# Layer-2 weight and G-column preparation moved into the last group of the main loop, with the w2 partition redrawn and the w0 buffers reused

A Trainium2 kernel in raw Bass, reviewed for correctness before it was run.

## The reference

~~~python
import numpy as np
import jax
import jax.numpy as jnp
def _softmax(x, axis=-1):
    return jax.nn.softmax(x, axis=axis)
def _gelu(x):
    return jax.nn.gelu(x, approximate=True)
def _silu(x):
    return jax.nn.silu(x)
def _sigmoid(x):
    return jax.nn.sigmoid(x)
def _layernorm(x, axis=-1, eps=1e-05):
    m = jnp.mean(x, axis=axis, keepdims=True)
    v = jnp.var(x, axis=axis, keepdims=True)
    return (x - m) / jnp.sqrt(v + eps)
def _scatter_add(tgt, idx, src, axis=0):
    return tgt.at[idx].add(src)
def _segment_sum(src, seg, n):
    return jax.ops.segment_sum(src, seg, n)
kernel_name = 'mk_rec_standalone_d1_rec_r8_11a73a'
def setup_inputs(seed: int=0):
    np.random.seed(seed)
    _w = jnp.asarray
    def _rec_inputs():
        import jax
        import jax.numpy as jnp
        _rk = jax.random.key(seed)
        r_x = -0.000611745 + 1.00059 * jax.random.normal(jax.random.fold_in(_rk, 1), (512, 39, 16), jnp.float32)
        return r_x
    r_x = _rec_inputs()
    def _L0_rec_setup():
        import jax, jax.numpy as jnp
        import numpy as np
        F0 = 39
        CIN_SIZES = [128, 128, 128]
        B, D = (512, 16)
        def _cin_forward(x, weights, biases):
            x0 = x
            xk = x
            fields = [F0] + CIN_SIZES
            outs = []
            for idx, s in enumerate(CIN_SIZES):
                fk = fields[idx]
                w = weights[idx].reshape(F0, fk, s)
                out = jnp.einsum('bid,bjd,ijs->bsd', x0, xk, w) + biases[idx][None, :, None]
                outs.append(out)
                xk = out
            res = jnp.concatenate(outs[1:], axis=1)
            return jnp.sum(res, axis=-1)
        key = jax.random.key(seed)
        ks = jax.random.split(key, 7)
        fields = [F0] + CIN_SIZES
        inp = {'x': jax.random.normal(ks[0], (B, F0, D), dtype=jnp.float32)}
        for i, s in enumerate(CIN_SIZES):
            m = fields[i] * F0
            inp[f'w{i}'] = jax.random.normal(ks[1 + 2 * i], (m, s), dtype=jnp.float32) * (2.0 / (m + s)) ** 0.5
            inp[f'b{i}'] = jax.random.normal(ks[2 + 2 * i], (s,), dtype=jnp.float32) * 0.02
        return inp
    _L0_rec_all = _L0_rec_setup()
    _L0_rec_in = {k: v for k, v in _L0_rec_all.items() if k in ('w0', 'b0', 'w1', 'b1', 'w2', 'b2')}
    del _L0_rec_all
    return {'r_x': r_x, 'L0_rec_w0': _L0_rec_in['w0'], 'L0_rec_b0': _L0_rec_in['b0'], 'L0_rec_w1': _L0_rec_in['w1'], 'L0_rec_b1': _L0_rec_in['b1'], 'L0_rec_w2': _L0_rec_in['w2'], 'L0_rec_b2': _L0_rec_in['b2']}
def reference(r_x, L0_rec_w0, L0_rec_b0, L0_rec_w1, L0_rec_b1, L0_rec_w2, L0_rec_b2):
    import jax
    import jax.numpy as jnp
    def _L0_rec_ref(x, w0, b0, w1, b1, w2, b2):
        import jax, jax.numpy as jnp
        import numpy as np
        F0 = 39
        CIN_SIZES = [128, 128, 128]
        B, D = (512, 16)
        def _cin_forward(x, weights, biases):
            x0 = x
            xk = x
            fields = [F0] + CIN_SIZES
            outs = []
            for idx, s in enumerate(CIN_SIZES):
                fk = fields[idx]
                w = weights[idx].reshape(F0, fk, s)
                out = jnp.einsum('bid,bjd,ijs->bsd', x0, xk, w) + biases[idx][None, :, None]
                outs.append(out)
                xk = out
            res = jnp.concatenate(outs[1:], axis=1)
            return jnp.sum(res, axis=-1)
        return _cin_forward(x, [w0, w1, w2], [b0, b1, b2])
    y = _L0_rec_ref(r_x, L0_rec_w0, L0_rec_b0, L0_rec_w1, L0_rec_b1, L0_rec_w2, L0_rec_b2)
    return y
_drawn_inputs = setup_inputs
def setup_inputs(seed=0):
    import zlib
    import numpy as np
    out = dict(_drawn_inputs(seed))
    spreads = {}
    factors = {'L0_rec_b0': 3.951}
    for name, (base, spread) in spreads.items():
        noise = np.random.default_rng([zlib.crc32(name.encode()), seed]).standard_normal(out[name].shape)
        drawn = base * np.exp(spread * noise) if base else spread * noise
        out[name] = jnp.asarray(drawn.astype(out[name].dtype))
    for name, factor in factors.items():
        out[name] = (out[name] * factor).astype(out[name].dtype)
    return out
~~~

## The kernel before

This version passed the check below.

~~~python
import concourse.bass as bass
from concourse import mybir
from contextlib import ExitStack
B, F, D, S = 512, 39, 16, 128
P = 128
N = B * D
NT = N // P
TG = 4
NG = NT // TG
GN = TG * P
BT = P // D
BG = TG * BT
PG = 2
SHIFTS = F // 2 + 1
SC = P // F
NCH = -(-SHIFTS // SC)
ROWS = [F * min(SC, SHIFTS - SC * c) for c in range(NCH)]
R = F * SC
XB = [(0, 4), (4, NCH)]
QI = 4
NQ = -(-F // QI)
WIDE = [min(QI, F - QI * k) for k in range(NQ)]
GQ = TG * NQ
VQ = [1, 3, 6, 8]
SQ = [0, 2, 4, 5, 7, 9]
NV, NS = len(VQ), len(SQ)
VOPS = QI * NV
ACC, SUM, RAW = 0, QI, 2 * QI
BIAS = RAW + WIDE[SQ[-1]]
SLOTS = BIAS + 1
ADDS = NS - 3
FOLD = 3
GC = F + 1
RING = 3
VBODY, SBODY = NV * TG * PG, NS * TG * PG
PAIRS_U, ROUND_U, SPLIT_U, LAYER0_U, SPACE = -3, 0, 3, 8, 4
def chunk_steps(u0):
    return {(u0 + SPACE * c) % GQ: (c, 1 if u0 + SPACE * c >= 0 else 2) for c in range(NCH)}
def early(u0):
    return [c for c in range(NCH) if u0 + SPACE * c < 0]
H0_ROUND_AT, H0_SPLIT_AT = 34, 36
FOLD_AT = [3, 6, 8]
INTO_G_AT = 1
COPY_G_AT = 4
BLOCKS_AT = 3
SUM_AT = [4, 5, 7]
HB = B // 2
HG = NG // 2
W2S = NCH * GN // 512
GR = 8
LATE = [1, 12]
LATE_COPY = [4, 15]
LATE_FOLD = [1, 3, 5]
W2_ROUND_AT = {4: 0, 8: 1, 9: 2}
W2_SPLIT_AT = {9: 0}
def last_use(index, ring, body):
    bank = index % ring
    same = [j for j in range(index) if j % ring == bank]
    return same[-1] if same else max(j for j in range(body) if j % ring == bank) - body
def build(nc, xt2, xn, w0p, w0q, w1, w2, b0, b1, b2, mask, ident, out):
    f32 = mybir.dt.float32
    f32r = mybir.dt.float32r
    ALU = mybir.AluOpType
    ACT = mybir.ActivationFunctionType
    AX = mybir.AxisListType
    ctx = ExitStack()
    with ctx:
        def sb(name, shape, dt=f32):
            return ctx.enter_context(nc.sbuf_tensor(name, shape, dt))
        def pb(name):
            return ctx.enter_context(nc.psum_tensor(name, [P, 512], f32))
        def sem(name):
            return ctx.enter_context(nc.semaphore(name))
        w0h = sb("w0h", [R, NCH, S], f32r)
        w0l = sb("w0l", [R, NCH, S], f32r)
        wh = sb("wh", [P, F * S], f32r)
        wl = sb("wl", [P, F * S], f32r)
        xa = [sb(f"xa{p}", [R, GN]) for p in range(2)]
        xb = sb("xb", [P, NCH, GN])
        xg = [sb(f"xg{p}", [P, TG, F]) for p in range(2)]
        xs = [sb(f"xs{p}", [P, TG, 2, F]) for p in range(2)]
        zf = [sb(f"zf{p}", [R, GN]) for p in range(2)]
        zh = [sb(f"zh{p}", [P, GN], f32r) for p in range(2)]
        zl = [sb(f"zl{p}", [P, GN], f32r) for p in range(2)]
        h0h = [sb(f"h0h{p}", [P, GN], f32r) for p in range(2)]
        h0l = [sb(f"h0l{p}", [P, GN], f32r) for p in range(2)]
        prod = sb("prod", [P, NS - 1, QI * S])
        slots = [sb(f"slots{p}", [P, SLOTS, S]) for p in range(2)]
        h1 = sb("h1", [P, S])
        h1h = sb("h1h", [P, S], f32r)
        h1l = sb("h1l", [P, S], f32r)
        xblk = [sb(f"xblk{p}", [P, 2, GC, BT], f32r) for p in range(2)]
        gg = [sb(f"gg{p}", [P, GC, BG]) for p in range(2)]
        G = sb("G", [P, NG, GC, BG])
        b0c = sb("b0c", [P, 1])
        b2c = sb("b2c", [P, 1])
        b2d = sb("b2d", [P, 1])
        msk = sb("msk", [P, BT])
        idn = sb("idn", [P, P])
        one = sb("one", [P, 1])
        def staged(rows, g, n):
            return G[0:rows, g:g - (-n // (GC * BG)), :, :].rearrange("p g c b -> p (g c b)")[:, 0:n]
        w0a, w0b, w0f = (staged(R, g, NCH * S).rearrange("p (c s) -> p c s", c=NCH) for g in range(3))
        w1f = staged(P, NG + (-F * S // (GC * BG)), F * S)
        w2f = xb[:, :, :].rearrange("p c n -> p (c n)")
        y1s, y2s = (s[:, :, :].rearrange("p c s -> p (c s)")[:, 0:B] for s in slots)
        osb = prod
        gh = [b[:, n * HB:(n + 1) * HB] for b in (h0h[0], *zh, h0h[1]) for n in range(2)]
        gl = [b[:, n * HB:(n + 1) * HB] for b in (h0l[0], *zl, h0l[1]) for n in range(2)]
        bankv = [pb(f"bankv{n}") for n in range(RING)]
        banks = [pb(f"banks{n}") for n in range(RING)]
        bankh = pb("bankh")
        bankg = pb("bankg")
        s_const = sem("const_loaded")
        s_w0in = sem("w0_loaded")
        s_w1in = [sem(f"w1_loaded{k}") for k in range(0, NQ, 2)]
        s_w2in = [sem(f"w2_loaded{n}") for n in range(2)]
        s_x = [sem(f"x_loaded{p}") for p in range(2)]
        s_xp = [sem(f"x_pairs_loaded{n}") for n in range(len(XB))]
        s_w0 = sem("w0_split")
        s_wh = sem("w_rounded")
        s_wl = sem("w_split")
        s_wv = sem("w2_rounded_by_vector")
        s_b2 = sem("b2_scaled")
        s_z = sem("pairs_made")
        s_zh = sem("pairs_rounded")
        s_zl = sem("pairs_split")
        s_l0 = sem("pairs_used")
        s_h0h = sem("h0_rounded")
        s_h0l = sem("h0_split")
        s_t = sem("quad_ready")
        s_v = sem("products_added")
        s_s = sem("quad_multiplied")
        s_q = sem("products_summed")
        s_f = sem("tile_folded")
        s_xs = sem("x_split")
        s_xk = sem("blocks_ready")
        s_mk = sem("constants_ready")
        s_g = sem("g_ready")
        s_ge = sem("g_copied")
        s_gs = [sem(f"g_stored{p}") for p in range(2)]
        s_gh = sem("g_rounded")
        s_gl = sem("g_split")
        s_gp = sem("g_split_by_gpsimd")
        s_gu = sem("g_used")
        s_yc = sem("y_halves_copied")
        s_yt = sem("y_turned")
        s_yo = sem("y_copied")
        s_out = sem("y_stored")
        block = ctx.enter_context(nc.Block())
        def bodies(eng, body):
            body(0, True, False)
            with eng.Fori(1, NG // PG - 1) as r:
                body(r, False, False)
            body(NG // PG - 1, False, True)
        def turns(r):
            for p in range(PG):
                for q in range(TG):
                    g = r * PG + p
                    yield g, p, q, g * TG + q, p * TG + q
        def columns(k):
            return slice(QI * S * k, QI * S * k + S * WIDE[k])
        def w2_staged(k):
            c = columns(k)
            c0 = c.start if k < W2S else c.start - W2S * 512
            return w2f[:, c0:c0 + c.stop - c.start]
        def half(ap):
            return ap.rearrange("p (g b) -> p g b", b=BG)
        def by_gpsimd(m):
            return m >= F and m % 6 == 0
        def earlier_by_gpsimd(m):
            return sum(by_gpsimd(n) for n in range(m))
        def w1_pair(k):
            return slice(QI * S * k, columns(min(k + 1, NQ - 1)).stop)
        @block.sync
        def _(sp):
            def load_pairs(col, p, n):
                x0 = xt2[0:F, bass.ds(col, GN)]
                lo, hi = XB[n]
                for s in range(SC):
                    if n == 0:
                        sp.dma_start(xa[p][s * F:(s + 1) * F, :], x0).then_inc(s_xp[n], 16)
                    m = min(hi, -(-(SHIFTS - s) // SC)) - lo
                    sp.dma_start(xb[s * F:(s + 1) * F, lo:lo + m, :],
                                 bass.AP(x0.tensor, x0.offset + (s + SC * lo) * N, [[N, F], [SC * N, m], [1, GN]])
                                 ).then_inc(s_xp[n], 16)
            def load_columns(tile, p):
                sp.dma_start(xg[p][:, :, :], xn[:, bass.ds(tile, TG), :]).then_inc(s_x[p], 16)
            load_pairs(0, 0, 0)
            load_pairs(0, 0, 1)
            load_columns(0, 0)
            for n, (lo, hi) in enumerate(XB):
                sp.wait_ge(s_z, hi)
                load_pairs(GN, 1, n)
            load_columns(TG, 1)
            def body(r, first, last):
                for p in range(PG):
                    g = r * PG + p
                    col, tile, before = (v if isinstance(v, int) else sp.snap(v)
                                         for v in ((g + 2) * GN, (g + 1) * TG, g - 1))
                    if not (first and p == 0):
                        if first:
                            sp.wait_ge(s_wl, NQ)
                        sp.wait_ge(s_ge, g * TG)
                        sp.dma_start(G[:, bass.ds(before, 1), :, :], gg[1 - p][:, :, :]).then_inc(s_gs[1 - p], 16)
                        if not (last and p == PG - 1):
                            load_columns(tile, 1 - p)
                    if not last:
                        for n, (lo, hi) in enumerate(XB):
                            sp.wait_ge(s_z, (g + 1) * NCH + hi)
                            load_pairs(col, p, n)
                    elif p == 0:
                        sp.wait_ge(s_z, NG * NCH)
                        sp.dma_start(w2f[:, 0:W2S * 512], w2[:, 0:W2S * 512]).then_inc(s_w2in[0], 16)
            bodies(sp, body)
            sp.wait_ge(s_wl, NQ + NQ - W2S)
            sp.dma_start(w2f[:, 0:F * S - W2S * 512], w2[:, W2S * 512:F * S]).then_inc(s_w2in[1], 16)
            sp.wait_ge(s_ge, NT)
            sp.dma_start(G[:, NG - 1:NG, :, :], gg[(NG - 1) % 2][:, :, :]).then_inc(s_gs[(NG - 1) % 2], 16)
            for bt in range(B // P):
                sp.wait_ge(s_yo, bt + 1)
                sp.dma_start(out[bt * P:(bt + 1) * P, :], osb[:, bt, 0:2 * S]).then_inc(s_out, 16)
            sp.wait_ge(s_out, 16 * (B // P))
        @block.scalar
        def _(act):
            act.dma_start(w0a, w0p).then_inc(s_w0in, 16)
            act.dma_start(w0b, w0q).then_inc(s_w0in, 16)
            act.dma_start(b0c[:, :], b0).then_inc(s_const, 16)
            act.dma_start(b2c[:, :], b2).then_inc(s_const, 16)
            for p in range(2):
                act.dma_start(slots[p][:, BIAS, :], b1.partition_broadcast(P)).then_inc(s_const, 16)
            act.dma_start(msk[:, :], mask).then_inc(s_const, 16)
            act.dma_start(idn[:, :], ident).then_inc(s_const, 16)
            for k in range(0, NQ, 2):
                act.dma_start(w1f[:, w1_pair(k)], w1[:, w1_pair(k)]).then_inc(s_w1in[k // 2], 16)
            def round_pairs(g, c, p):
                e = (p + c) % 2
                act.wait_ge(s_z, g * NCH + (c + 1))
                if not (isinstance(g, int) and g == 0 and c < 2):
                    act.wait_ge(s_l0, g * NCH + (c - 1))
                nc.scalar.activation(zh[e][0:ROWS[c], :], zf[e][0:ROWS[c], :], ACT.Copy).then_inc(s_zh, 1)
            def round_h0(g, p):
                act.wait_ge(s_l0, (g + 1) * NCH)
                nc.scalar.activation(h0h[p][:, :], bankh[:, :], ACT.Identity,
                                     bias=b0c[:, 0:1]).then_inc(s_h0h, 1)
            def copy_g(t, ti):
                q, p = ti % TG, ti // TG % 2
                act.wait_ge(s_g, t + 1)
                nc.scalar.activation(gg[p][:, :, q * BT:(q + 1) * BT],
                                     bankg[:, 0:GC * BT].rearrange("p (c b) -> p c b", b=BT),
                                     ACT.Copy).then_inc(s_ge, 1)
            def round_w1(k):
                act.wait_ge(s_w1in[k // 2], 16)
                nc.scalar.activation(wh[:, columns(k)], w1f[:, columns(k)], ACT.Copy).then_inc(s_wh, 1)
            act.wait_ge(s_mk, 3)
            nc.scalar.activation(b2d[:, :], one[:, :], ACT.Identity).then_inc(s_b2, 1)
            act.wait_ge(s_w0, 1)
            nc.scalar.activation(w0h[:, :, :], w0f, ACT.Copy).then_inc(s_w0, 1)
            for c in range(NCH):
                round_pairs(0, c, 0)
                if c >= NCH - 3:
                    round_w1(c - (NCH - 3))
            act.wait_ge(s_const, 16 * 6)
            round_h0(0, 0)
            for k in range(3, NQ):
                round_w1(k)
            for c in early(ROUND_U):
                round_pairs(1, c, 1)
            act.wait_ge(s_b2, 1)
            nc.scalar.mul(b2d[:, :], b2c[:, :], float(D)).then_inc(s_b2, 1)
            def round_w2(k):
                act.wait_ge(s_t, NG * GQ - NQ + k + 1)
                act.wait_ge(s_w2in[k >= W2S], 16)
                nc.scalar.activation(wh[:, columns(k)], w2_staged(k), ACT.Copy).then_inc(s_wh, 1)
            def body(r, first, last):
                for g, p, q, t, ti in turns(r):
                    if q == 0:
                        act.wait_ge(s_x[p], (r + 1) * 16)
                    for k in range(NQ):
                        u = q * NQ + k
                        if k in SQ:
                            n = SQ.index(k)
                            act.wait_ge(s_t, g * GQ + (u + 1))
                            if n == 0 and not (first and ti == 0):
                                act.wait_ge(s_v, t * VOPS + (QI - VOPS))
                            elif n < NS - 1 and not (first and ti == 0):
                                act.wait_ge(s_q, t * ADDS + (max(n - 1, 1) - ADDS))
                            elif n == NS - 1 and not (first and ti < 2):
                                act.wait_ge(s_f, t * FOLD + (1 - 2 * FOLD))
                            bank = banks[(ti * NS + n) % RING]
                            for m in range(WIDE[k]):
                                i = QI * k + m
                                to = prod[:, n, m * S:(m + 1) * S] if n < NS - 1 else slots[ti % 2][:, RAW + m, :]
                                a = nc.scalar.activation(to, bank[:, m * S:(m + 1) * S], ACT.Copy,
                                                         scale=xg[p][:, q, i:i + 1])
                            a.then_inc(s_s, 1)
                        c, ahead = chunk_steps(ROUND_U).get(u, (0, 0))
                        if ahead and not (last and p + ahead >= PG):
                            round_pairs(g + ahead, c, (p + ahead) % 2)
                        if u == H0_ROUND_AT and not (last and p == PG - 1):
                            round_h0(g + 1, 1 - p)
                        if last and ti == TG * PG - 1 and W2_ROUND_AT.get(k, 1) % 2 == 0:
                            round_w2(W2_ROUND_AT[k])
                        if k == COPY_G_AT and not (first and ti < 2):
                            if q == 2 and not first:
                                act.wait_ge(s_gs[p], r * 16)
                            copy_g(t - 2, (ti - 2) % (TG * PG))
            bodies(act, body)
            for h in range(2):
                act.wait_ge(s_gs[0], 16 * (h + 1) * HG // 2)
                act.wait_ge(s_gs[1], 16 * (h + 1) * HG // 2)
                for i in range(F):
                    m = h * F + i
                    if h == 0 and i % (2 * QI) == QI and i // QI + 3 < NQ:
                        round_w2(i // QI + 3)
                    if m >= GR:
                        act.wait_ge(s_gu, m - GR + 1)
                    nc.scalar.activation(half(gh[m % GR]), G[:, h * HG:(h + 1) * HG, i, :],
                                         ACT.Copy).then_inc(s_gh, 1)
                    if h == 0 and i in LATE_COPY:
                        t = NT - 2 + LATE_COPY.index(i)
                        copy_g(t, t % (TG * PG))
                    if h == 1 and i == 4:
                        act.wait_ge(s_b2, 2)
                        act.wait_ge(s_gu, F)
                        act.wait_ge(s_f, NT * FOLD)
                        nc.scalar.activation(half(y1s), G[:, :, F, :], ACT.Copy).then_inc(s_yc, 1)
                        nc.scalar.activation(y2s[:, 0:HB], bankv[0][:, 0:HB], ACT.Identity,
                                             bias=b2d[:, 0:1]).then_inc(s_yc, 1)
            act.wait_ge(s_gu, 2 * F)
            nc.scalar.activation(y2s[:, HB:B], bankv[1][:, 0:HB], ACT.Identity,
                                 bias=b2d[:, 0:1]).then_inc(s_yc, 1)
        @block.vector
        def _(dve):
            def pairs(g, c, p):
                e = (p + c) % 2
                for n, (lo, hi) in enumerate(XB):
                    if c == lo:
                        dve.wait_ge(s_xp[n], (g + 1) * 16 * SC * (2 - n))
                if not (isinstance(g, int) and g == 0 and c < 2):
                    dve.wait_ge(s_zl, g * NCH + (c - 1))
                nc.vector.tensor_tensor(zf[e][0:ROWS[c], :], xa[p][0:ROWS[c], :], xb[0:ROWS[c], c, :],
                                        ALU.mult).then_inc(s_z, 1)
            def split_first(c):
                dve.wait_ge(s_zh, c + 1)
                nc.vector.tensor_tensor(zl[c % 2][0:ROWS[c], :], zf[c % 2][0:ROWS[c], :],
                                        zh[c % 2][0:ROWS[c], :].bitcast(f32), ALU.subtract).then_inc(s_zl, 1)
            def split_h0(g, p):
                dve.wait_ge(s_h0h, g + 1)
                nc.vector.scalar_tensor_tensor(out=h0l[p][:, :], in0=bankh[:, :], scalar=b0c[:, 0:1],
                                               in1=h0h[p][:, :].bitcast(f32), op0=ALU.add,
                                               op1=ALU.subtract).then_inc(s_h0l, 1)
            def fold(t, a, step):
                if step == 0:
                    dve.wait_ge(s_s, (t + 1) * NS)
                    dve.wait_ge(s_q, (t + 1) * ADDS)
                    dve.wait_ge(s_v, (t + 1) * VOPS)
                    if not (isinstance(t, int) and t == 0):
                        dve.wait_ge(s_f, t * FOLD)
                    nc.vector.tensor_reduce(h1[:, :], slots[a][:, :, :].rearrange("p c s -> p s c"),
                                            AX.X, ALU.add).then_inc(s_f, 1)
                elif step == 1:
                    dve.wait_ge(s_f, t * FOLD + 1)
                    if not (isinstance(t, int) and t == 0):
                        dve.wait_ge(s_g, t)
                    nc.vector.tensor_copy(h1h[:, :], h1[:, :]).then_inc(s_f, 1)
                else:
                    dve.wait_ge(s_f, t * FOLD + 2)
                    nc.vector.tensor_tensor(h1l[:, :], h1[:, :], h1h[:, :].bitcast(f32),
                                            ALU.subtract).then_inc(s_f, 1)
            dve.wait_ge(s_w0in, 32)
            nc.vector.tensor_tensor(w0f, w0a, w0b, ALU.add).then_inc(s_w0, 1)
            for c in range(NCH):
                pairs(0, c, 0)
                if c >= 1:
                    split_first(c - 1)
            split_first(NCH - 1)
            for k in range(NQ):
                dve.wait_ge(s_wh, k + 1)
                nc.vector.tensor_tensor(wl[:, columns(k)], w1f[:, columns(k)], wh[:, columns(k)].bitcast(f32),
                                        ALU.subtract).then_inc(s_wl, 1)
                if k == 0:
                    dve.wait_ge(s_const, 16 * 6)
                    split_h0(0, 0)
            for c in early(PAIRS_U):
                pairs(1, c, 1)
            def round_w2(k):
                dve.wait_ge(s_t, NG * GQ - NQ + k + 1)
                dve.wait_ge(s_w2in[k >= W2S], 16)
                nc.vector.tensor_copy(wh[:, columns(k)], w2_staged(k)).then_inc(s_wv, 1)
            def body(r, first, last):
                for g, p, q, t, ti in turns(r):
                    a = ti % 2
                    if q == 0:
                        dve.wait_ge(s_x[p], (r + 1) * 16)
                    for k in range(NQ):
                        u = q * NQ + k
                        if k in VQ:
                            n = VQ.index(k)
                            dve.wait_ge(s_t, g * GQ + (u + 1))
                            if n == 0:
                                dve.wait_ge(s_s, t * NS + 1)
                            for m in range(QI):
                                i = QI * k + m
                                if n:
                                    dve.wait_ge(s_v, t * VOPS + (QI * (n - 1) + m + 1))
                                part = slots[a][:, ACC + m, :]
                                nc.vector.scalar_tensor_tensor(
                                    out=part, in0=bankv[(ti * NV + n) % RING][:, m * S:(m + 1) * S],
                                    scalar=xg[p][:, q, i:i + 1],
                                    in1=part if n else prod[:, 0, m * S:(m + 1) * S],
                                    op0=ALU.mult, op1=ALU.add).then_inc(s_v, 1)
                        c, ahead = chunk_steps(PAIRS_U).get(u, (0, 0))
                        if ahead and not (last and p + ahead >= PG):
                            pairs(g + ahead, c, (p + ahead) % 2)
                        if u == H0_SPLIT_AT and not (last and p == PG - 1):
                            split_h0(g + 1, 1 - p)
                        if last and ti == TG * PG - 1 and W2_ROUND_AT.get(k, 0) % 2:
                            round_w2(W2_ROUND_AT[k])
                        if k in FOLD_AT and not (first and ti == 0):
                            fold(t - 1, 1 - a, FOLD_AT.index(k))
            bodies(dve, body)
            for h in range(2):
                for i in range(F):
                    m = h * F + i
                    if h == 0 and i % (2 * QI) == 0 and i // QI + 3 < NQ:
                        round_w2(i // QI + 3)
                    if not by_gpsimd(m):
                        dve.wait_ge(s_gh, m + 1)
                        nc.vector.tensor_tensor(half(gl[m % GR]), G[:, h * HG:(h + 1) * HG, i, :],
                                                half(gh[m % GR]).bitcast(f32), ALU.subtract).then_inc(s_gl, 1)
                    if h == 0 and i in LATE_FOLD:
                        fold(NT - 1, (NT - 1) % 2, LATE_FOLD.index(i))
            for bt in range(B // P):
                dve.wait_ge(s_yt, bt + 1)
                nc.vector.tensor_copy(osb[:, bt, 0:2 * S], banks[bt % 2][:, 0:2 * S]).then_inc(s_yo, 1)
        @block.gpsimd
        def _(pool):
            for p in range(2):
                nc.gpsimd.memset(xblk[p][:, :, :, :].bitcast(f32), 0.0).then_inc(s_mk, 1)
            nc.gpsimd.memset(one[:, :], 1.0).then_inc(s_mk, 1)
            pool.wait_ge(s_w0, 2)
            nc.gpsimd.tensor_tensor(w0l[:, :, :], w0f, w0h[:, :, :].bitcast(f32), ALU.subtract).then_inc(s_w0, 1)
            pool.wait_ge(s_mk, 3)
            pool.wait_ge(s_const, 16 * 6)
            for p in range(2):
                nc.gpsimd.tensor_copy(xblk[p][:, 0, F, :], msk[:, :]).then_inc(s_mk, 1)
            def split_pairs(g, c, p):
                e = (p + c) % 2
                pool.wait_ge(s_zh, g * NCH + (c + 1))
                nc.gpsimd.tensor_tensor(zl[e][0:ROWS[c], :], zf[e][0:ROWS[c], :],
                                        zh[e][0:ROWS[c], :].bitcast(f32), ALU.subtract).then_inc(s_zl, 1)
            for c in early(SPLIT_U):
                split_pairs(1, c, 1)
            def split_w2(k):
                if k % 2:
                    pool.wait_ge(s_wv, k // 2 + 1)
                else:
                    pool.wait_ge(s_wh, NQ + k // 2 + 1)
                nc.gpsimd.tensor_tensor(wl[:, columns(k)], w2_staged(k), wh[:, columns(k)].bitcast(f32),
                                        ALU.subtract).then_inc(s_wl, 1)
            def body(r, first, last):
                for g, p, q, t, ti in turns(r):
                    a = ti % 2
                    sums = slots[a][:, SUM:SUM + QI, :].rearrange("p c s -> p (c s)")
                    if q == 0:
                        pool.wait_ge(s_x[p], (r + 1) * 16)
                        nc.gpsimd.tensor_tensor(xs[p][:, :, 0, :].bitcast(f32r), xg[p][:, :, :],
                                                one[:, :].unsqueeze(2).broadcast_to([P, TG, F]),
                                                ALU.mult).then_inc(s_xs, 1)
                        pool.wait_ge(s_xs, 2 * g + 1)
                        nc.gpsimd.tensor_tensor(xs[p][:, :, 1, :], xg[p][:, :, :], xs[p][:, :, 0, :],
                                                ALU.subtract).then_inc(s_xs, 1)
                        pool.wait_ge(s_xs, 2 * g + 2)
                    for k in range(NQ):
                        u = q * NQ + k
                        if k in SUM_AT:
                            n = SUM_AT.index(k) + 2
                            pool.wait_ge(s_s, t * NS + (n + 1))
                            if n == 2:
                                if not (first and ti < 2):
                                    pool.wait_ge(s_f, t * FOLD + (1 - 2 * FOLD))
                                nc.gpsimd.tensor_tensor(sums, prod[:, 1, :], prod[:, 2, :],
                                                        ALU.add).then_inc(s_q, 1)
                            else:
                                pool.wait_ge(s_q, t * ADDS + (n - 2))
                                nc.gpsimd.tensor_tensor(sums, sums, prod[:, n, :], ALU.add).then_inc(s_q, 1)
                        c, ahead = chunk_steps(SPLIT_U).get(u, (0, 0))
                        if ahead and not (last and p + ahead >= PG):
                            split_pairs(g + ahead, c, (p + ahead) % 2)
                        if last and ti == TG * PG - 1 and k in W2_SPLIT_AT:
                            split_w2(W2_SPLIT_AT[k])
                        if k == BLOCKS_AT:
                            if first and ti < 2:
                                pool.wait_ge(s_mk, 5)
                            else:
                                pool.wait_ge(s_g, t - 1)
                            nc.gpsimd.tensor_tensor(
                                xblk[a][:, :, 0:F, :], xs[p][:, q, :, :].unsqueeze(3).broadcast_to([P, 2, F, BT]),
                                msk[:, :].unsqueeze(1).unsqueeze(1).broadcast_to([P, 2, F, BT]),
                                ALU.mult).then_inc(s_xk, 1)
            bodies(pool, body)
            for k in range(NQ):
                if k not in W2_SPLIT_AT.values():
                    split_w2(k)
            for m in range(F, 2 * F):
                if by_gpsimd(m):
                    pool.wait_ge(s_gh, m + 1)
                    nc.gpsimd.tensor_tensor(half(gl[m % GR]), G[:, HG:NG, m - F, :],
                                            half(gh[m % GR]).bitcast(f32), ALU.subtract).then_inc(s_gp, 1)
        @block.tensor
        def _(pe):
            def product(o, ah, al, bh, bl, start=True, stop=True):
                nc.tensor.matmul(o, ah, bh, start=start, stop=False)
                nc.tensor.matmul(o, ah, bl, start=False, stop=False)
                return nc.tensor.matmul(o, al, bh, start=False, stop=stop)
            def layer0(g, c, p):
                n, e = ROWS[c], (p + c) % 2
                pe.wait_ge(s_zl, g * NCH + (c + 1))
                product(bankh[:, :], w0h[0:n, c, :], w0l[0:n, c, :], zh[e][0:n, :], zl[e][0:n, :],
                        start=(c == 0), stop=(c == NCH - 1)).then_inc(s_l0, 1)
            def into_g(t, a):
                pe.wait_ge(s_f, (t + 1) * FOLD)
                pe.wait_ge(s_xk, t + 1)
                if not (isinstance(t, int) and t == 0):
                    pe.wait_ge(s_ge, t)
                product(bankg[:, 0:GC * BT], h1h[:, :], h1l[:, :],
                        xblk[a][:, 0, :, :].rearrange("p c b -> p (c b)"),
                        xblk[a][:, 1, :, :].rearrange("p c b -> p (c b)")).then_inc(s_g, 1)
            pe.wait_ge(s_w0, 3)
            for c in range(NCH):
                layer0(0, c, 0)
            def body(r, first, last):
                for g, p, q, t, ti in turns(r):
                    for k in range(NQ):
                        u = q * NQ + k
                        if u == 0:
                            pe.wait_ge(s_h0l, g + 1)
                        if first and ti == 0:
                            pe.wait_ge(s_wl, k + 1)
                        if k in VQ:
                            index = ti * NV + VQ.index(k)
                            before = last_use(index, RING, VBODY)
                            if not (first and before < 0):
                                pe.wait_ge(s_v, t * VOPS + QI * (before + 1 - ti * NV))
                            bank = bankv[index % RING]
                        else:
                            index = ti * NS + SQ.index(k)
                            before = last_use(index, RING, SBODY)
                            if not (first and before < 0):
                                pe.wait_ge(s_s, t * NS + (before + 1 - ti * NS))
                            bank = banks[index % RING]
                        columns_q = slice(q * P, (q + 1) * P)
                        product(bank[:, 0:S * WIDE[k]], h0h[p][:, columns_q], h0l[p][:, columns_q],
                                wh[:, columns(k)], wl[:, columns(k)]).then_inc(s_t, 1)
                        c, ahead = chunk_steps(LAYER0_U).get(u, (0, 0))
                        if ahead and not (last and p + ahead >= PG):
                            if c == 0:
                                pe.wait_ge(s_h0l, g + 1)
                            layer0(g + ahead, c, (p + ahead) % 2)
                        if k == INTO_G_AT and not (first and ti < 2):
                            into_g(t - 2, ti % 2)
            bodies(pe, body)
            for h in range(2):
                for i in range(F):
                    m = h * F + i
                    if h == 0 and i % QI == 0:
                        pe.wait_ge(s_wl, NQ + i // QI + 1)
                    if by_gpsimd(m):
                        pe.wait_ge(s_gp, earlier_by_gpsimd(m) + 1)
                    else:
                        pe.wait_ge(s_gl, m - earlier_by_gpsimd(m) + 1)
                    product(bankv[h][:, 0:HB], wh[:, i * S:(i + 1) * S], wl[:, i * S:(i + 1) * S],
                            gh[m % GR], gl[m % GR], start=(i == 0), stop=(i == F - 1)).then_inc(s_gu, 1)
                    if h == 0 and i in LATE:
                        t = NT - 2 + LATE.index(i)
                        into_g(t, t % 2)
            for bt in range(B // P):
                if bt == 0:
                    pe.wait_ge(s_yc, 2)
                if bt * P == HB:
                    pe.wait_ge(s_yc, 3)
                if bt >= 2:
                    pe.wait_ge(s_yo, bt - 1)
                nc.tensor.transpose(banks[bt % 2][:, 0:S], y1s[:, bt * P:(bt + 1) * P], idn[:, :])
                nc.tensor.transpose(banks[bt % 2][:, S:2 * S], y2s[:, bt * P:(bt + 1) * P],
                                    idn[:, :]).then_inc(s_yt, 1)
def kernel(r_x, L0_rec_w0, L0_rec_b0, L0_rec_w1, L0_rec_b1, L0_rec_w2, L0_rec_b2):
    import numpy as np
    import concourse.bacc as bacc
    from concourse.bass_utils import run_bass_kernel_spmd
    x = np.asarray(r_x)
    xt = x.transpose(1, 0, 2).reshape(F, N)
    w0 = np.asarray(L0_rec_w0).reshape(F, F, S)
    w0p = np.zeros((R, NCH, S), w0.dtype)
    w0q = np.zeros((R, NCH, S), w0.dtype)
    i = np.arange(F)
    for k in range(SHIFTS):
        c, r = divmod(k, SC)
        w0p[r * F:(r + 1) * F, c] = w0[i, (i + k) % F]
        if k:
            w0q[r * F:(r + 1) * F, c] = w0[(i + k) % F, i]
    arrays = {
        "xt2": np.concatenate([xt, xt[:SC * NCH]], axis=0),
        "xn": x.reshape(NT, BT, F, D).transpose(1, 3, 0, 2).reshape(P, NT, F),
        "w0p": w0p,
        "w0q": w0q,
        "w1": np.asarray(L0_rec_w1).reshape(F, S, S).transpose(1, 0, 2).reshape(S, F * S),
        "w2": np.asarray(L0_rec_w2).reshape(F, S, S).transpose(1, 0, 2).reshape(S, F * S),
        "b0": np.asarray(L0_rec_b0).reshape(S, 1),
        "b1": np.asarray(L0_rec_b1).reshape(S),
        "b2": np.asarray(L0_rec_b2).reshape(S, 1),
        "mask": np.kron(np.eye(BT, dtype=np.float32), np.ones((D, 1), np.float32)),
        "ident": np.eye(P, dtype=np.float32),
    }
    nc = bacc.Bacc("TRN2", target_bir_lowering=False, num_devices=1)
    ins, args = {}, []
    for name, a in arrays.items():
        ins[f"in_{name}"] = np.ascontiguousarray(a)
        args.append(nc.dram_tensor(f"in_{name}", a.shape, mybir.dt.from_np(a.dtype), kind="ExternalInput").ap())
    args.append(nc.dram_tensor("out_y", (B, 2 * S), mybir.dt.float32, kind="ExternalOutput").ap())
    build(nc, *args)
    r = run_bass_kernel_spmd(nc, [ins], core_ids=[0])
    return r.results[0]["out_y"]
~~~

## The change

The change shortens the stretch between the main loop and the final layer. The first two parts of w2 are rounded and split into the `w0h`/`w0l` buffers, which are free once layer 0 has ended. The first six G columns are rounded and split during the last group, in buffers that group does not use. A new partition `W2P` of the 39 field blocks keeps each part inside one destination and sets the staging and refill points, so TensorE can begin the last layer with operands already prepared.

~~~diff
--- before.py
+++ after.py
@@ -45,15 +45,22 @@
 BLOCKS_AT = 3
 SUM_AT = [4, 5, 7]
 HB = B // 2
 HG = NG // 2
-W2S = NCH * GN // 512
+W2P = [0, QI, NCH] + list(range(NCH + QI, F, QI)) + [F]
+W2N = len(W2P) - 1
+W2E = 2
+W2S = max(k for k in range(W2N) if S * W2P[k] <= NCH * GN)
+W2F = min(k for k in range(W2N) if W2P[k] >= F - W2P[W2S])
 GR = 8
 LATE = [1, 12]
 LATE_COPY = [4, 15]
 LATE_FOLD = [1, 3, 5]
-W2_ROUND_AT = {4: 0, 8: 1, 9: 2}
-W2_SPLIT_AT = {9: 0}
+W2_ROUND_U = {8: 0, 13: 1, 37: 3, 38: 2}
+W2_SPLIT_U = {13: 0, 17: 1}
+G_ROUND_U = {0: 0, 1: 1, 4: 2, 5: 3, 12: 4, 16: 5}
+G_SPLIT_U = {5: 0, 6: 1, 9: 2, 10: 3, 17: 4, 21: 5}
+W2_ROUND_I = {6: 4, 9: 5, 14: 6, 17: 7, 22: 8, 25: 9}
 def last_use(index, ring, body):
     bank = index % ring
     same = [j for j in range(index) if j % ring == bank]
     return same[-1] if same else max(j for j in range(body) if j % ring == bank) - body
@@ -70,10 +77,10 @@
         def pb(name):
             return ctx.enter_context(nc.psum_tensor(name, [P, 512], f32))
         def sem(name):
             return ctx.enter_context(nc.semaphore(name))
-        w0h = sb("w0h", [R, NCH, S], f32r)
-        w0l = sb("w0l", [R, NCH, S], f32r)
+        w0h = sb("w0h", [P, NCH, S], f32r)
+        w0l = sb("w0l", [P, NCH, S], f32r)
         wh = sb("wh", [P, F * S], f32r)
         wl = sb("wl", [P, F * S], f32r)
         xa = [sb(f"xa{p}", [R, GN]) for p in range(2)]
         xb = sb("xb", [P, NCH, GN])
@@ -160,11 +167,17 @@
                     yield g, p, q, g * TG + q, p * TG + q
         def columns(k):
             return slice(QI * S * k, QI * S * k + S * WIDE[k])
         def w2_staged(k):
-            c = columns(k)
-            c0 = c.start if k < W2S else c.start - W2S * 512
-            return w2f[:, c0:c0 + c.stop - c.start]
+            lo, hi = (S * (i - (k >= W2S) * W2P[W2S]) for i in W2P[k:k + 2])
+            return w2f[:, lo:hi]
+        def w2_split(k):
+            c = slice(S * W2P[k], S * W2P[k + 1])
+            if k < W2E:
+                return tuple(w[:, :, :].rearrange("p c s -> p (c s)")[:, c] for w in (w0h, w0l))
+            return wh[:, c], wl[:, c]
+        def last_quad(k):
+            return (NT - 1) * NQ + (W2P[k + 1] - 1) // QI + 1
         def half(ap):
             return ap.rearrange("p (g b) -> p g b", b=BG)
         def by_gpsimd(m):
             return m >= F and m % 6 == 0
@@ -210,12 +223,12 @@
                             sp.wait_ge(s_z, (g + 1) * NCH + hi)
                             load_pairs(col, p, n)
                     elif p == 0:
                         sp.wait_ge(s_z, NG * NCH)
-                        sp.dma_start(w2f[:, 0:W2S * 512], w2[:, 0:W2S * 512]).then_inc(s_w2in[0], 16)
+                        sp.dma_start(w2f[:, 0:S * W2P[W2S]], w2[:, 0:S * W2P[W2S]]).then_inc(s_w2in[0], 16)
             bodies(sp, body)
-            sp.wait_ge(s_wl, NQ + NQ - W2S)
-            sp.dma_start(w2f[:, 0:F * S - W2S * 512], w2[:, W2S * 512:F * S]).then_inc(s_w2in[1], 16)
+            sp.wait_ge(s_wl, NQ + W2F)
+            sp.dma_start(w2f[:, 0:S * (F - W2P[W2S])], w2[:, S * W2P[W2S]:S * F]).then_inc(s_w2in[1], 16)
             sp.wait_ge(s_ge, NT)
             sp.dma_start(G[:, NG - 1:NG, :, :], gg[(NG - 1) % 2][:, :, :]).then_inc(s_gs[(NG - 1) % 2], 16)
             for bt in range(B // P):
                 sp.wait_ge(s_yo, bt + 1)
@@ -254,9 +267,9 @@
                 nc.scalar.activation(wh[:, columns(k)], w1f[:, columns(k)], ACT.Copy).then_inc(s_wh, 1)
             act.wait_ge(s_mk, 3)
             nc.scalar.activation(b2d[:, :], one[:, :], ACT.Identity).then_inc(s_b2, 1)
             act.wait_ge(s_w0, 1)
-            nc.scalar.activation(w0h[:, :, :], w0f, ACT.Copy).then_inc(s_w0, 1)
+            nc.scalar.activation(w0h[0:R, :, :], w0f, ACT.Copy).then_inc(s_w0, 1)
             for c in range(NCH):
                 round_pairs(0, c, 0)
                 if c >= NCH - 3:
                     round_w1(c - (NCH - 3))
@@ -268,11 +281,23 @@
                 round_pairs(1, c, 1)
             act.wait_ge(s_b2, 1)
             nc.scalar.mul(b2d[:, :], b2c[:, :], float(D)).then_inc(s_b2, 1)
             def round_w2(k):
-                act.wait_ge(s_t, NG * GQ - NQ + k + 1)
+                if k >= W2E:
+                    act.wait_ge(s_t, last_quad(k))
+                else:
+                    act.wait_ge(s_l0, NG * NCH)
                 act.wait_ge(s_w2in[k >= W2S], 16)
-                nc.scalar.activation(wh[:, columns(k)], w2_staged(k), ACT.Copy).then_inc(s_wh, 1)
+                nc.scalar.activation(w2_split(k)[0], w2_staged(k), ACT.Copy).then_inc(s_wh, 1)
+            def round_g(m):
+                h, i = m // F, m % F
+                if i == 0:
+                    act.wait_ge(s_gs[0], 16 * (h + 1) * HG // 2)
+                    act.wait_ge(s_gs[1], 16 * (h + 1) * HG // 2)
+                if m >= GR:
+                    act.wait_ge(s_gu, m - GR + 1)
+                nc.scalar.activation(half(gh[m % GR]), G[:, h * HG:(h + 1) * HG, i, :],
+                                     ACT.Copy).then_inc(s_gh, 1)
             def body(r, first, last):
                 for g, p, q, t, ti in turns(r):
                     if q == 0:
                         act.wait_ge(s_x[p], (r + 1) * 16)
@@ -298,26 +323,23 @@
                         if ahead and not (last and p + ahead >= PG):
                             round_pairs(g + ahead, c, (p + ahead) % 2)
                         if u == H0_ROUND_AT and not (last and p == PG - 1):
                             round_h0(g + 1, 1 - p)
-                        if last and ti == TG * PG - 1 and W2_ROUND_AT.get(k, 1) % 2 == 0:
-                            round_w2(W2_ROUND_AT[k])
+                        if last and p == PG - 1 and W2_ROUND_U.get(u, 1) % 2 == 0:
+                            round_w2(W2_ROUND_U[u])
+                        if last and p == PG - 1 and u in G_ROUND_U:
+                            round_g(G_ROUND_U[u])
                         if k == COPY_G_AT and not (first and ti < 2):
                             if q == 2 and not first:
                                 act.wait_ge(s_gs[p], r * 16)
                             copy_g(t - 2, (ti - 2) % (TG * PG))
             bodies(act, body)
             for h in range(2):
-                act.wait_ge(s_gs[0], 16 * (h + 1) * HG // 2)
-                act.wait_ge(s_gs[1], 16 * (h + 1) * HG // 2)
                 for i in range(F):
-                    m = h * F + i
-                    if h == 0 and i % (2 * QI) == QI and i // QI + 3 < NQ:
-                        round_w2(i // QI + 3)
-                    if m >= GR:
-                        act.wait_ge(s_gu, m - GR + 1)
-                    nc.scalar.activation(half(gh[m % GR]), G[:, h * HG:(h + 1) * HG, i, :],
-                                         ACT.Copy).then_inc(s_gh, 1)
+                    if h == 0 and W2_ROUND_I.get(i, 1) % 2 == 0:
+                        round_w2(W2_ROUND_I[i])
+                    if h * F + i not in G_ROUND_U.values():
+                        round_g(h * F + i)
                     if h == 0 and i in LATE_COPY:
                         t = NT - 2 + LATE_COPY.index(i)
                         copy_g(t, t % (TG * PG))
                     if h == 1 and i == 4:
@@ -384,11 +406,19 @@
                     split_h0(0, 0)
             for c in early(PAIRS_U):
                 pairs(1, c, 1)
             def round_w2(k):
-                dve.wait_ge(s_t, NG * GQ - NQ + k + 1)
+                if k >= W2E:
+                    dve.wait_ge(s_t, last_quad(k))
+                else:
+                    dve.wait_ge(s_l0, NG * NCH)
                 dve.wait_ge(s_w2in[k >= W2S], 16)
-                nc.vector.tensor_copy(wh[:, columns(k)], w2_staged(k)).then_inc(s_wv, 1)
+                nc.vector.tensor_copy(w2_split(k)[0], w2_staged(k)).then_inc(s_wv, 1)
+            def split_g(m):
+                h, i = m // F, m % F
+                dve.wait_ge(s_gh, m + 1)
+                nc.vector.tensor_tensor(half(gl[m % GR]), G[:, h * HG:(h + 1) * HG, i, :],
+                                        half(gh[m % GR]).bitcast(f32), ALU.subtract).then_inc(s_gl, 1)
             def body(r, first, last):
                 for g, p, q, t, ti in turns(r):
                     a = ti % 2
                     if q == 0:
@@ -414,22 +444,22 @@
                         if ahead and not (last and p + ahead >= PG):
                             pairs(g + ahead, c, (p + ahead) % 2)
                         if u == H0_SPLIT_AT and not (last and p == PG - 1):
                             split_h0(g + 1, 1 - p)
-                        if last and ti == TG * PG - 1 and W2_ROUND_AT.get(k, 0) % 2:
-                            round_w2(W2_ROUND_AT[k])
+                        if last and p == PG - 1 and W2_ROUND_U.get(u, 0) % 2:
+                            round_w2(W2_ROUND_U[u])
+                        if last and p == PG - 1 and u in G_SPLIT_U:
+                            split_g(G_SPLIT_U[u])
                         if k in FOLD_AT and not (first and ti == 0):
                             fold(t - 1, 1 - a, FOLD_AT.index(k))
             bodies(dve, body)
             for h in range(2):
                 for i in range(F):
                     m = h * F + i
-                    if h == 0 and i % (2 * QI) == 0 and i // QI + 3 < NQ:
-                        round_w2(i // QI + 3)
-                    if not by_gpsimd(m):
-                        dve.wait_ge(s_gh, m + 1)
-                        nc.vector.tensor_tensor(half(gl[m % GR]), G[:, h * HG:(h + 1) * HG, i, :],
-                                                half(gh[m % GR]).bitcast(f32), ALU.subtract).then_inc(s_gl, 1)
+                    if h == 0 and W2_ROUND_I.get(i, 0) % 2:
+                        round_w2(W2_ROUND_I[i])
+                    if m not in G_SPLIT_U.values() and not by_gpsimd(m):
+                        split_g(m)
                     if h == 0 and i in LATE_FOLD:
                         fold(NT - 1, (NT - 1) % 2, LATE_FOLD.index(i))
             for bt in range(B // P):
                 dve.wait_ge(s_yt, bt + 1)
@@ -439,9 +469,9 @@
             for p in range(2):
                 nc.gpsimd.memset(xblk[p][:, :, :, :].bitcast(f32), 0.0).then_inc(s_mk, 1)
             nc.gpsimd.memset(one[:, :], 1.0).then_inc(s_mk, 1)
             pool.wait_ge(s_w0, 2)
-            nc.gpsimd.tensor_tensor(w0l[:, :, :], w0f, w0h[:, :, :].bitcast(f32), ALU.subtract).then_inc(s_w0, 1)
+            nc.gpsimd.tensor_tensor(w0l[0:R, :, :], w0f, w0h[0:R, :, :].bitcast(f32), ALU.subtract).then_inc(s_w0, 1)
             pool.wait_ge(s_mk, 3)
             pool.wait_ge(s_const, 16 * 6)
             for p in range(2):
                 nc.gpsimd.tensor_copy(xblk[p][:, 0, F, :], msk[:, :]).then_inc(s_mk, 1)
@@ -456,10 +486,10 @@
                 if k % 2:
                     pool.wait_ge(s_wv, k // 2 + 1)
                 else:
                     pool.wait_ge(s_wh, NQ + k // 2 + 1)
-                nc.gpsimd.tensor_tensor(wl[:, columns(k)], w2_staged(k), wh[:, columns(k)].bitcast(f32),
-                                        ALU.subtract).then_inc(s_wl, 1)
+                rounded, rest = w2_split(k)
+                nc.gpsimd.tensor_tensor(rest, w2_staged(k), rounded.bitcast(f32), ALU.subtract).then_inc(s_wl, 1)
             def body(r, first, last):
                 for g, p, q, t, ti in turns(r):
                     a = ti % 2
                     sums = slots[a][:, SUM:SUM + QI, :].rearrange("p c s -> p (c s)")
@@ -487,10 +517,10 @@
                                 nc.gpsimd.tensor_tensor(sums, sums, prod[:, n, :], ALU.add).then_inc(s_q, 1)
                         c, ahead = chunk_steps(SPLIT_U).get(u, (0, 0))
                         if ahead and not (last and p + ahead >= PG):
                             split_pairs(g + ahead, c, (p + ahead) % 2)
-                        if last and ti == TG * PG - 1 and k in W2_SPLIT_AT:
-                            split_w2(W2_SPLIT_AT[k])
+                        if last and p == PG - 1 and u in W2_SPLIT_U:
+                            split_w2(W2_SPLIT_U[u])
                         if k == BLOCKS_AT:
                             if first and ti < 2:
                                 pool.wait_ge(s_mk, 5)
                             else:
@@ -499,10 +529,10 @@
                                 xblk[a][:, :, 0:F, :], xs[p][:, q, :, :].unsqueeze(3).broadcast_to([P, 2, F, BT]),
                                 msk[:, :].unsqueeze(1).unsqueeze(1).broadcast_to([P, 2, F, BT]),
                                 ALU.mult).then_inc(s_xk, 1)
             bodies(pool, body)
-            for k in range(NQ):
-                if k not in W2_SPLIT_AT.values():
+            for k in range(W2N):
+                if k not in W2_SPLIT_U.values():
                     split_w2(k)
             for m in range(F, 2 * F):
                 if by_gpsimd(m):
                     pool.wait_ge(s_gh, m + 1)
@@ -563,15 +593,17 @@
             bodies(pe, body)
             for h in range(2):
                 for i in range(F):
                     m = h * F + i
-                    if h == 0 and i % QI == 0:
-                        pe.wait_ge(s_wl, NQ + i // QI + 1)
+                    part = sum(i >= start for start in W2P) - 1
+                    if h == 0 and i == W2P[part]:
+                        pe.wait_ge(s_wl, NQ + part + 1)
                     if by_gpsimd(m):
                         pe.wait_ge(s_gp, earlier_by_gpsimd(m) + 1)
                     else:
                         pe.wait_ge(s_gl, m - earlier_by_gpsimd(m) + 1)
-                    product(bankv[h][:, 0:HB], wh[:, i * S:(i + 1) * S], wl[:, i * S:(i + 1) * S],
+                    rounded, rest = (w[:, (i - W2P[part]) * S:(i - W2P[part] + 1) * S] for w in w2_split(part))
+                    product(bankv[h][:, 0:HB], rounded, rest,
                             gh[m % GR], gl[m % GR], start=(i == 0), stop=(i == F - 1)).then_inc(s_gu, 1)
                     if h == 0 and i in LATE:
                         t = NT - 2 + LATE.index(i)
                         into_g(t, t % 2)
~~~

## The check

The check is the build for the chip, then a run in the instruction-level simulator with its race detector on. The run must end, and the outputs must be finite and agree with the reference within bounds. The ways it can end:

A. it passes
B. a data race: two accesses to the same memory (SBUF, PSUM or DRAM) that nothing orders, a PSUM bank conflict among them
C. a semaphore race: a wait that different increments can meet, or an increment or clear that is not ordered with a wait and can change what the wait sees
D. deadlock or hang: instructions wait on each other for ever, whether the build finds the cycle, the simulator stops, or the run times out
E. NaN or inf turns up in an output or on the way
F. wrong values: finite, but they differ from the reference by more than the check allows
G. a read of memory that was never written or still holds another tile's data, or an access out of bounds
H. the build refuses the kernel: no space, an operand or instruction that the hardware rules do not allow, or a check of the builder such as low-precision accumulation
I. the chip stops the program with an error

## The review, before the run

**Constants.** `W2P` = [0,4,7,11,15,19,23,27,31,35,39], so `W2N` = 10, `W2S` = 7 (27 blocks fit in `xb`) and `W2F` = 4.

**w2 staging: safe.**
- The first DMA fills 27 blocks after `s_z` reaches 112, when every read of `xb` is done.
- The refill overwrites blocks 0–11, which touch parts 0–3. `sp.wait_ge(s_wl, NQ + W2F)` waits for all four splits.
- Parts 7–9 map to staged blocks 0–11 and wait on `s_w2in[1]`.

**w0h/w0l reuse: safe.**
- Parts 0 and 1 fill exactly 7·128 columns.
- Both rounders wait for `s_l0` ≥ 112, so layer 0 has finished its reads.
- GpSimd inherits that order through `s_wh`/`s_wv`.
- The buffers now have 128 rows, and all 128 are written before the last layer reads them.

**wh/wl: safe.** `last_quad(k)` gives 633 for part 2 (blocks 7–10, quads 1 and 2) and 640 for part 9.

**Semaphore counts: safe.**
- ScalarE rounds 0,2,4,6,8, taking `s_wh` from 11 to 15.
- VectorE rounds 1,3,5,7,9, taking `s_wv` from 1 to 5.
- GpSimd splits in order 0–9, taking `s_wl` from 11 to 20.
- `s_gh` and `s_gl` still count m in order.

**Early G buffers: safe.**
- `gh[0..1]` are `h0h[0]`. `round_g(0)` follows ScalarE's wait for `s_t` ≥ 601, so group 14 is finished.
- `gh[2..5]` are `zh`, free since `round_h0(15, 1)` waited for `s_l0` ≥ 112.
- `gh[6..7]` are `h0h[1]`, written only after `s_t` ≥ 640.
- The `gl` writes follow through `s_gh`.
- G groups 0–7 are stored by then, as the `s_gs` ≥ 64 waits require.

**Deadlock: none found.** VectorE's splits at u = 5…21 wait for ScalarE at u = 0…16. In the tail each part is rounded at least eight columns before TensorE needs it. The late folds, copies and `into_g` calls still chain forward.

**PSUM at the start of the last layer: not safe.** The first tail product writes `bankv[0][:, 0:HB]` with `start=True`. TensorE's waits just before it are `s_wl` ≥ 11 and `s_gl` ≥ 1.

Before the change, the first increment of `s_gl` came after VectorE had left its whole body. That wait therefore also proved that VectorE had finished reading the `bankv` banks.

Now `s_gl` reaches 1 at u = 5 of group 15 (`G_SPLIT_U`). `s_wl` reaches 11 at u = 13 (`W2_SPLIT_U`). Both can be met about two tiles before the end, so neither covers the last tile.

In the last tile, ti = 7 and the VectorE quads have indices 28–31, in banks 1, 2, 0, 1. Quad k = 6 is index 30, so VectorE reads `bankv[0]` there in four `scalar_tensor_tensor` instructions. They raise `s_v` to 63·16+9 … 63·16+12.

TensorE's last `s_v` wait is for index 31, whose bank was previously used by index 28. It asks only for 63·16+4. The product at k = 9 waits for `s_s` ≥ 63·6+3, which is ScalarE's k = 4 and says nothing about VectorE's k = 6. The tail adds no `s_v` wait.

So the TensorE write to `bankv[0]` and VectorE's last reads of it are unordered. Columns 0–255 overlap directly for m = 0 and 1. For m = 2 and 3 it is still the same bank and quadrants, which the Trainium skill's PSUM page calls a collision whatever the columns. Three quads of TensorE work usually separate the two, but that is timing and not order.

`bankv[1]` in the second half is safe, since its first product waits for an `s_gl` value from VectorE's tail.

**Numerics:** unchanged in kind; the same three-term products over the same blocks.

The least trusted place is the first `product(bankv[h][:, 0:HB], …)` of the tail.

Chances: A 9%, B 83%, C 2%, D 2%, E 0.5%, F 1.5%, G 1%, H 0.7%, I 0.3%.

Forecast: B

## The result

The version failed with a data race.

~~~text
PsumBankConflict: PSUM bank conflict (core 0): DVE READ(bankv0) and the earlier PE WRITE(bankv0) both use PSUM bank 0, partitions 0-31, and nothing orders them: the earlier instruction is PE instruction #2448 and engine DVE is only synchronized with PE instructions through #2433. Two engines may not access one 2048-byte PSUM bank within the same 32-partition quadrant at the same time, reads included and whether or not their bytes overlap (here partitions 0-127 on PE and 0-127 on DVE): the bank is one single-ported RAM per partition and the hardware does not arbitrate. On trn2 the NEFF runs to completion and NRT reports TRAINIUM_NC_ERROR_TYPE_PSUM_COLLISION (NRT_EXEC_COMPLETED_WITH_ERR, code 1004), a colliding read can return corrupted data and a colliding Activation or DVE write is mostly dropped; measured for every pairing of a PE write, an Activation read or write and a DVE read or write in one block, clean across quadrants and across banks. Order the two with a semaphore wait, or put them on different banks. (neuron-cc's scheduler fences such pairs, in a pass concourse does not run; Tile serializes the accesses to each PSUM bank.)
Prior Instruction I-5708 :  PE Matmult out=[dt.float32@bankv0_set:[[512, 128], [1, 256]]] in=[dt.float32r@h0h0_set+256:[[512, 128], [1, 256]], dt.float32r@w0l_set+128:[[896, 128], [1, 128]]] start_tensor_calc=False stop_tensor_calc=False tile_size=(128, 128) tile_position=(0, 0)  update:S[g_used]++1
Current Instruction I-3381 : DVE TensorScalarPtr wait:S[products_added]>=1013 out=[dt.float32@slots1_set:[[1536, 128], [1, 128]]] in=[dt.float32@bankv0_set:[[512, 128], [1, 128]], dt.float32@xg1_set+141:[[156, 128], [1, 1]], dt.float32@slots1_set:[[1536, 128], [1, 128]]] op0=AluOpType.mult reverse0=False op1=AluOpType.add reverse1=False apply_transpose=False is_tensor_scalar_addr=False is_scalar_tensor_tensor=True is_tensor_tensor_scan=False negate_second_output=False  update:S[products_added]++1
~~~

## The repair

A later version passed the same check. Against the failing version:

~~~diff
--- before.py
+++ after.py
@@ -116,6 +116,7 @@
         gl = [b[:, n * HB:(n + 1) * HB] for b in (h0l[0], *zl, h0l[1]) for n in range(2)]
         bankv = [pb(f"bankv{n}") for n in range(RING)]
         banks = [pb(f"banks{n}") for n in range(RING)]
+        banky = [bankv[(VBODY + h) % RING] for h in range(2)]
         bankh = pb("bankh")
         bankg = pb("bankg")
         s_const = sem("const_loaded")
@@ -347,10 +348,10 @@
                         act.wait_ge(s_gu, F)
                         act.wait_ge(s_f, NT * FOLD)
                         nc.scalar.activation(half(y1s), G[:, :, F, :], ACT.Copy).then_inc(s_yc, 1)
-                        nc.scalar.activation(y2s[:, 0:HB], bankv[0][:, 0:HB], ACT.Identity,
+                        nc.scalar.activation(y2s[:, 0:HB], banky[0][:, 0:HB], ACT.Identity,
                                              bias=b2d[:, 0:1]).then_inc(s_yc, 1)
             act.wait_ge(s_gu, 2 * F)
-            nc.scalar.activation(y2s[:, HB:B], bankv[1][:, 0:HB], ACT.Identity,
+            nc.scalar.activation(y2s[:, HB:B], banky[1][:, 0:HB], ACT.Identity,
                                  bias=b2d[:, 0:1]).then_inc(s_yc, 1)
         @block.vector
         def _(dve):
@@ -592,6 +593,7 @@
                             into_g(t - 2, ti % 2)
             bodies(pe, body)
             for h in range(2):
+                pe.wait_ge(s_v, NT * VOPS + QI * (last_use(h + VBODY, RING, VBODY) + 1 - VBODY))
                 for i in range(F):
                     m = h * F + i
                     part = sum(i >= start for start in W2P) - 1
@@ -602,7 +604,7 @@
                     else:
                         pe.wait_ge(s_gl, m - earlier_by_gpsimd(m) + 1)
                     rounded, rest = (w[:, (i - W2P[part]) * S:(i - W2P[part] + 1) * S] for w in w2_split(part))
-                    product(bankv[h][:, 0:HB], rounded, rest,
+                    product(banky[h][:, 0:HB], rounded, rest,
                             gh[m % GR], gl[m % GR], start=(i == 0), stop=(i == F - 1)).then_inc(s_gu, 1)
                     if h == 0 and i in LATE:
                         t = NT - 2 + LATE.index(i)
~~~

## Which parts matter

Each of these was run through the same check:

- only the part of the repair at lines 119 to 119 (from `bankh = pb("bankh")`) of the failing version: failed with a data race, as before
- only the part of the repair at lines 595 to 595 (from `for i in range(F):`) of the failing version: failed with a data race, as before
- the repair without its part at lines 350 to 353 (from `nc.scalar.activation(y2s[:, 0:HB], bankv[0][:, 0:HB], ACT.Identity,`) of the failing version: failed with a data race ("PsumBankConflict: PSUM bank conflict (core 0): Activation READ(bankv0) and the earlier PE WRITE(bankv0) both use PSUM bank 0, partitions 0-31, and nothing orders them: the earlier instruction is PE instruction #2571 and engine Activation is only synchronized with PE instructions through #2565. Two engines may not access one 2048-byte PSUM bank within the same 32-partition quadrant at the same time, reads included and whether or not their bytes overlap (here partitions 0-127 on PE and 0-127 on Activation): the bank is one single-ported RAM per partition a")
- the repair without its part at lines 595 to 595 (from `for i in range(F):`) of the failing version: failed with a data race ("PsumBankConflict: PSUM bank conflict (core 0): PE WRITE(bankv2) and the earlier DVE READ(bankv2) both use PSUM bank 2, partitions 0-31, and nothing orders them: the earlier instruction is DVE instruction #1355 and engine PE is only synchronized with DVE instructions through #1351. Two engines may not access one 2048-byte PSUM bank within the same 32-partition quadrant at the same time, reads included and whether or not their bytes overlap (here partitions 0-127 on DVE and 0-127 on PE): the bank is one single-ported RAM per partition and the hardware does")
- the repair without its part at lines 605 to 605 (from `product(bankv[h][:, 0:HB], rounded, rest,`) of the failing version: failed with a data race, as before

## Why

**The place.** The first tail product on TensorE is `product(bankv[h][:, 0:HB], rounded, rest,` with h = 0. It overwrites columns 0–255 of `bankv[0]`, and nothing before it waits for VectorE's last reads of that bank.

**Which read.** The message's DVE instruction reads `xg1_set+141`. That is 3·39 + 24, so q = 3 and i = 24, which is quad k = 6, m = 0. Its wait of 1013 is `t * VOPS + (QI * (n - 1) + m + 1)` with VOPS = 16, t = 63 and n = 2. Quad 6 of the last tile has ring index 7·4 + 2 = 30, and 30 % 3 = 0, so it sits in `bankv[0]`.

**Which write.** The PE instruction takes `h0h0_set+256` (`gh[1]`) and `w0l_set+128`, so it is the third matmul of tail column i = 1. After quad 6's last matmul come nine matmuls for k = 7, 8, 9 and six for i = 0 and 1. That is the distance from #2433 to #2448. VectorE's wait on `s_t` for quad 6 covers nothing later.

**Why TensorE could be there.**
- Its last `s_v` wait in the loop is for index 31, whose bank was last used by index 28. That asks for 1008 + 4 = 1012, the end of quad 1. Quad 3 raises `s_v` to 1016 and quad 6 to 1020.
- The tail then waits only for `s_wl` ≥ 11 and `s_gl` ≥ 1, and ≥ 2 for i = 1.
- Before the change, the first `s_gl` increment came after VectorE's whole main loop, so that wait also proved the banks were read.
- `G_SPLIT_U` now makes those increments at u = 5 and 6 of the last group, and `W2_SPLIT_U` moves the first w2 split to u = 13. The hidden order is gone.

The exposure ends after i = 1. `into_g(62)` follows that product and waits for `s_f` ≥ 189, which VectorE reaches at k = 8 of the last tile. This fits #2448 being the last write before the conflict.

**The repair.** `VBODY` is 32, so `banky` is `bankv[2]` then `bankv[0]`: the sums continue the ring at indices 32 and 33. The new wait is the ring's own rule.
- For h = 0 the last use is index 29, giving 1024 − 8 = 1016, the end of quad 3 in bank 2.
- For h = 1 it is index 30, giving 1020, the end of quad 6 in bank 0.

**What the runs of parts show.**
- The wait alone fails as before: 1016 does not cover quad 6, and the write is still to `bankv[0]`.
- Everything but the wait moves the conflict to `bankv2`. TensorE is then ordered only through DVE #1351, four instructions before the read #1355, which matches 1012 against 1016.
- Without the new destination in `product`, the old conflict returns.
- Without the new ScalarE source banks, ScalarE reads `bankv0` while the second half's sums are written there. That part only keeps readers with the writer.
- The definition of `banky` alone changes nothing.

So the wait supplies real order, and the bank choice makes that wait sufficient while letting TensorE start one VectorE quad sooner. This is a cure, not a silencing. Keeping `bankv[0]` and `bankv[1]` and waiting for `s_v` ≥ 1020 before h = 0 should also serve, not run.

The part sizes in `W2P`, the w0 buffer reuse and the refill points are untouched by the repair. The run stopped at the conflict, so how far the output would have been off is not shown.

## On a chip

Yes, harm is possible: the Trainium skill's PSUM page says two engines on one bank and quadrant are not arbitrated, colliding reads return wrong data and the run ends with status 1004. By the code, if TensorE gets ahead as it did in the simulator, the `start=True` product also overwrites quad 6's first 256 columns before VectorE reads them. No chip run is shown.

## The review in hindsight

The review forecast B and named the bank, the read and the missing order. The deciding step was asking what the old wait had proved: "That wait therefore also proved that VectorE had finished reading the `bankv` banks." It then set 1012 against 1017–1020.

Two points were looser. "Three quads of TensorE work usually separate the two" suggests that the reads normally come first, but in the simulator TensorE had written columns i = 0 and 1 before VectorE reached quad 6. The index 31 wait already lets TensorE run ahead that far.

"The tail adds no `s_v` wait" is true, yet the review does not mention that `into_g` after i = 1 waits on `s_f`, which limits the unordered writes to the first two columns.

## What to carry to other kernels

When an increment is moved earlier in its engine's program, list everything that its waiters used to learn from it, not only the buffer it is named for. Here a semaphore about G columns had also been, at the tail's first write, the only proof that VectorE had finished reading `bankv[0]`. A loop's epilogue that reuses a ring of banks needs to be ordered after the last reader of the bank it takes, as the loop itself is, and the ring index tells which reader that is. Here, changing to another bank of the ring without that wait moved the conflict to `bankv2`.
